# A change to a kernel

A Trainium2 kernel in raw Bass. Each change is traced through the code before it is run; then its result is given, and at the end why.

## The inputs

From the reference program:

~~~python
kernel_name = 'mk_gnn_resnorm_d4_gnn_r8_260f5a'
~~~

The reference program's inputs, by name, type and shape:

~~~text
x: float32 [1250, 512]
src: int32 [21250]
dst: int32 [21250]
edge_attr_4: float32 [21250, 4]
edge_attr_8: float32 [21250, 8]
L0_gnn_W_gat: float32 [512, 512]
L0_gnn_att_src: float32 [8, 64]
L0_gnn_att_dst: float32 [8, 64]
L0_gnn_gat_bias: float32 [512]
L0_gnn_bn_gamma: float32 [512]
L0_gnn_bn_beta: float32 [512]
L0_gnn_W_skip: float32 [512, 512]
L0_gnn_b_skip: float32 [512]
L1_gnn_W_up0: float32 [128, 128]
L1_gnn_W_up1: float32 [128, 128]
L1_gnn_W_mlp1: float32 [8, 64]
L1_gnn_W_mlp2: float32 [64, 64]
L1_gnn_W_mlp3: float32 [64, 64]
L1_gnn_W_mlp4: float32 [64, 512]
L1_gnn_W_out0: float32 [256, 128]
L1_gnn_W_out1: float32 [256, 128]
L2_gnn_W: float32 [512, 512]
L2_gnn_a: float32 [1024, 1]
L2_gnn_base_w: float32 [512, 512]
L2_gnn_spline_w: float32 [512, 512, 8]
L3_gnn_w: float32 [512, 1024]
~~~

## The kernel

This version passes the check below. Parts that the changes do not touch are left out, as marked.

~~~python
import numpy as np
import concourse.bass as bass
from concourse import mybir
from contextlib import ExitStack
N, D, E = 1250, 512, 21250
H, C = 8, 64
MUL, HID = 128, 64
NP, NB = 125, 10
KT = D // 128
EC = E // NP
GT = 4
GS = GT * 128
# ... lines 13 to 15 left out
R_DL, R_SRCF, R_SRCI, R_Y, R_F = 0, 1, 2, 4, 8
# ... lines 17 to 22 left out
NSPL = 8
# ... lines 24 to 47 left out
SB4 = (1, 2, 7, 6)
assert E // (EXACT + 1) <= MAXBIG
assert NB % WR == 0 and G % 4 == 0
HB = NB // 2
# ... lines 52 to 74 left out
def build(nc, a, out):
# ... lines 76 to 83 left out
    with ctx:
# ... lines 85 to 98 left out
        z_rows = dram("z_rows", (2 * N, D))
# ... lines 100 to 104 left out
        cnt_s = sb("cnt_s", [NP, NB, N], u16)
# ... lines 106 to 123 left out
        outdeg, big, keep = (sb(name, [NP, NB]) for name in ("outdeg", "big", "keep"))
# ... lines 125 to 172 left out
        rows4 = cnt_s[:, 2:4, :].rearrange("p a n -> p (a n)").bitcast(f32)
        blk_i, dl_i = at(12520, [NP, EC], i32), at(12790, [NP, EC], i32)
        blk_e = at(12700, [NP, EC], f16)
        mask_e = cnt_s[:].rearrange("p b n -> p (b n)")[:, 0:NDB * EC].rearrange("p (b e) -> p b e", b=NDB)
# ... lines 177 to 198 left out
        tile_oh = cnt_s[:].rearrange("p b n -> p (b n)")[:, 4 * N:4 * N + SBUFS * PR * 2 * NT].bitcast(f16)\
# ... lines 200 to 261 left out
        cen = sb("cen", [128, NSPL])
# ... lines 263 to 265 left out
        cnt50 = nc.alloc_sbuf_tensor_at("cnt50", [128, NB, N], f32r, offset=arena_at + 4 * 4328)
        z_hi = nc.alloc_sbuf_tensor_at("z_hi", [128, NB, D], f32r, offset=arena_at + 4 * 18896)
# ... lines 268 to 339 left out
        s_p3_ok = sem("s_p3_ok")
# ... lines 341 to 370 left out
        s_sp_free = sem("s_sp_free")
# ... lines 372 to 413 left out
        s_z_cp = sem("s_z_cp")
        s_zlo_ok = sem("s_zlo_ok")
        s_big_ok = sem("s_big_ok")
        s_big_ps = sem("s_big_ps")
        s_cntrow_out = sem("s_cntrow_out")
        s_zrow_out = sem("s_zrow_out")
        s_bigrow_in = sem("s_bigrow_in")
# ... lines 421 to 462 left out
        def _(sp):
# ... lines 464 to 521 left out
            sp.dma_start(w_o1, kview(a["L1_gnn_W_out1"])).then_inc(s_w1_in, 16)
            sp.dma_start(w_l2, kview(a["L2_gnn_W"])).then_inc(s_wl2_in, 16)
            sp.dma_start(a2r[:], a["L2_gnn_a"].rearrange("(r p) k -> r (p k)", p=128)).then_inc(s_wl2_in, 16)
            def load_h3(pair, par):
                sp.dma_start(h3[:, par, :], h3_rows[bass.ds(pair, 1), :, :].rearrange("q p n -> (q p) n"))\
                  .then_inc(s_h3_in0 if par == 0 else s_h3_in1, 16)
            def load_recs(pair, par):
                sp.dma_start(gld[:, par, :], recs.rearrange("(p i t) k -> i p (t k)", i=NDG, t=TP)
                             [bass.ds(pair, 1), :, :].rearrange("i p k -> (i p) k"))\
                  .then_inc(s_gld_in0 if par == 0 else s_gld_in1, 16)
            for par in range(2):
                load_recs(par, par)
                load_h3(par, par)
            for b in range(NB):
                sp.wait_ge(s_xup_cp, b + 1)
                sp.dma_start(xup[b * NP:(b + 1) * NP, :], xup_st[:, b % 2, :]).then_inc(s_xup_out0 if b % 2 == 0 else s_xup_out1, 16)
            with sp.Fori(0, G // 4 - 1) as i:
                for par in range(2):
                    sp.wait_ge(s_gidx_ok, i * 2 + (par + 1))
                    load_recs(i * 2 + (par + 2), par)
                    sp.wait_ge(s_tpw_ps, i * (2 * TP) + TP * (par + 1))
                    load_h3(i * 2 + (par + 2), par)
            sp.wait_ge(s_p2_ok, 2 * NB)
            spl = a["spline_wT"].rearrange("q (k p) n -> q p k n", p=128)
            def spline_weights(q, slot):
                sp.dma_start(w_sp[:, slot, :].rearrange("p (k n) -> p k n", k=KT),
                             spl[bass.ds(q, 1), :, :, :].rearrange("q p k n -> (q p) k n"))\
                  .then_inc(s_wsp_in0 if slot == 0 else s_wsp_in1, 16)
            spline_weights(0, 1)
            sp.wait_ge(s_psum_ok, NB)
            sp.dma_start(base_w.rearrange("p (k n) -> p k n", k=KT), kview(a["base_wT"])).then_inc(s_wl2_in, 16)
            spline_weights(1, 0)
            sp.dma_start(cnt_rows.rearrange("(b p) n -> p b n", p=NP), cnt_s[:]).then_inc(s_cntrow_out, 16)
            with sp.Fori(0, NSPL // 2 - 1) as i:
                for par in range(2):
                    sp.wait_ge(s_sp_free, i * 2 + (par + 3))
                    spline_weights(i * 2 + (par + 2), 1 - par)
            with sp.Fori(0, NSPL // 2) as i:
                for par in range(2):
                    sp.wait_ge(s_sp_free, i * 2 + (NSPL + par + 1))
                    spline_weights(i * 2 + par, 1 - par)
            wl3 = a["w_l3T"].rearrange("(q k p) n -> q p k n", p=128, q=2)
            sp.wait_ge(s_silu_ok, 3)
            sp.wait_ge(s_sv_ok, 2 * NSPL)
            sp.dma_start(w_near, wl3[1]).then_inc(s_wl2_in, 16)
            sp.wait_ge(s_basis_ok, 2 * NSPL)
            sp.wait_ge(s_wl2_in, 64)
            sp.dma_start(w_self, wl3[0]).then_inc(s_wl2_in, 16)
            for b in range(NB):
                sp.wait_ge(s_z_cp, b + 1)
                sp.dma_start(z_rows[b * NP:(b + 1) * NP, :], z_hi[:NP, b, :].bitcast(f32)).then_inc(s_zrow_out, 16)
                sp.wait_ge(s_zlo_ok, b + 1)
                sp.dma_start(z_rows[N + b * NP:N + (b + 1) * NP, :], z_lo[:NP, b, :].bitcast(f32)).then_inc(s_zrow_out, 16)
            for b in range(NB):
                sp.wait_ge(s_x_ok, 3 * NB + b + 1)
                sp.dma_start(out[b * NP:(b + 1) * NP, :], x_sb[:, b, :]).then_inc(s_out_done, 16)
            sp.wait_ge(s_out_done, 16 * NB)
        @block.gpsimd
        def _(pool):
            pool.memset(upper[:], 1.0)
            pool.memset(ident[:], 0.0)
            pool.memset(ones[:], 1.0)
            pool.memset(epsc[:], EPS)
            pool.memset(w_m1[:], 0.0)
            pool.memset(att_d, 0.0)
            pool.memset(b_rows, 0.0)
            pool.memset(w_m2[:], 0.0)
            pool.memset(w_m3[:], 0.0).then_inc(s_wdiag_zero, 1)
            pool.memset(wa[:], 0.0)
            pool.memset(wa2[:], 0.0)
            for r in range(4):
                pool.memset(w64[:, r:r + 1], float(64 ** r))
            for r in range(WP):
                pool.memset(w32[:, r:r + 1], float(32 ** r))
            pool.memset(gidx[:], 0).then_inc(s_const0, 1)
            pool.iota(iota_src[:], pattern=[[1, N]], base=0, channel_multiplier=0, allow_small_or_imprecise_dtypes=True)
            pool.iota(iota_dst[:], pattern=[[1, NP]], base=0, channel_multiplier=0, allow_small_or_imprecise_dtypes=True)
            pool.iota(iota2[:].rearrange("p (c t) -> p c t", t=2), pattern=[[1, NT], [0, 2]], base=0, channel_multiplier=0,
                      allow_small_or_imprecise_dtypes=True)
            pool.iota(cen[:], pattern=[[1, NSPL]], base=0, channel_multiplier=0, allow_small_or_imprecise_dtypes=True)
            pool.iota(node_no[:], pattern=[[NP, NB]], base=0, channel_multiplier=1, allow_small_or_imprecise_dtypes=True)
            pool.wait_ge(s_const0, 1)
            pool.affine_select(out=upper[:], in_=upper[:], compare_op=ALU.is_gt, fill=0.0, base=0,
                               pattern=[[1, 128]], channel_multiplier=-1)
            pool.affine_select(out=ident[:], in_=ident[:], compare_op=ALU.not_equal, fill=1.0, base=0,
                               pattern=[[-1, 128]], channel_multiplier=1).then_inc(s_consts, 1)
            pool.wait_ge(s_recs_clear, 16 * NQ)
            pool.wait_ge(s_rec_ok, 1)
            for c in range(EC):
                j, sent = c // SB, s_scattered0 if (c // SB) % 2 == 0 else s_scattered1
                if c % SB == 0 and j >= 2:
                    pool.wait_ge(sent, 16 * SB * (j // 2))
                    pool.nop(nofuse=True)
                pool.indirect_dma_start(out=recs, out_offset=bass.IndirectOffsetOnAxis(pos[:, c:c + 1], 0),
                                        in_=rec[:, c, :], in_offset=None).then_inc(sent, 16)
            for h in range(HROWS + 2, H):
                pool.wait_ge(s_asb_free, h + 1)
                pool.nop(nofuse=True)
                pool.dma_start(as_b[:, h % 2, :], as_rows[h:h + 1, :].to_broadcast([NP, N]))\
                    .then_inc(s_asb_in1 if h == HROWS + 2 else s_asb_in2, 16)
# ... lines 622 to 626 left out
                for q in range(2):
                    pool.dma_start(den_rows[bass.ds(i * 2 + q, 1), :], drow[q * C:q * C + 1, :]).then_inc(s_den_io, 16)
                pool.wait_ge(s_den_io, i * 96 + 32)
                pool.nop(nofuse=True)
                pool.dma_start(dcol[:], den_rows[bass.ds(i * 2, 2), :].rearrange("h (p j) -> p h j", p=NP)).then_inc(s_den_io, 16)
                pool.wait_ge(s_rrow_ok, i + 1)
                pool.nop(nofuse=True)
                pool.dma_start(rec_rows[bass.ds(i * 2, 2), :].rearrange("h (p j) -> p h j", p=NP), rcol[:]).then_inc(s_den_io, 16)
                pool.wait_ge(s_den_io, i * 96 + 64)
                pool.wait_ge(s_norm_ok, i + 1)
                pool.nop(nofuse=True)
                for q in range(2):
                    pool.dma_start(rrow[q * C:(q + 1) * C, :], rec_rows[bass.ds(i * 2 + q, 1), :].to_broadcast([C, N]))\
                        .then_inc(s_den_io, 16)
            pool.wait_ge(s_head_free, H + 1)
            pool.nop(nofuse=True)
            pool.dma_start(den_rows[H - 2:H - 1, :], drow[0:1, :]).then_inc(s_den_io, 16)
            pool.wait_ge(s_den_io, DEN_IO + 16)
            pool.nop(nofuse=True)
            pool.dma_start(dcol[:, 0, :], den_rows[H - 2:H - 1, :].rearrange("h (p j) -> p (h j)", p=NP)).then_inc(s_den_io, 16)
            pool.wait_ge(s_rrow_ok, H // 2)
            pool.nop(nofuse=True)
            pool.dma_start(rec_rows[H - 2:H - 1, :].rearrange("h (p j) -> p (h j)", p=NP), rcol[:, 0, :]).then_inc(s_den_io, 16)
            pool.wait_ge(s_den_io, DEN_IO + 48)
            pool.wait_ge(s_norm_ok, H // 2)
            pool.nop(nofuse=True)
            pool.dma_start(rrow[0:C, :], rec_rows[H - 2:H - 1, :].to_broadcast([C, N])).then_inc(s_den_io, 16)
            pool.wait_ge(s_pv_done, WR + H * NB)
            pool.memset(acc, 0.0).then_inc(s_acc_zero, 1)
            with pool.Fori(0, G // 4) as i:
                for par in range(2):
                    pool.wait_ge(s_gld_in0 if par == 0 else s_gld_in1, i * 16 + 16)
                    pool.nop(nofuse=True)
                    g3 = gld[:, par, :]
                    pool.wait_ge(s_sel_ok, i * (2 * TP) + (TP * par + TP))
                    pool.nop(nofuse=True)
                    pool.tensor_copy(gidx[:, par, :], g3.bitcast(u32).rearrange("p (t k) -> p t k", k=RW)[:, :, R_SRCI])
                    pool.tensor_copy(gslot[:, par, :], g3).then_inc(s_gidx_ok, 1)
                    pool.wait_ge(s_gidx_ok, i * 2 + (par + 1))
                    if par == 0:
                        pool.wait_ge(s_xup_out0, 16 * NB // 2)
                        pool.wait_ge(s_xup_out1, 16 * NB // 2)
                    pool.nop(nofuse=True)
                    for m in range(TP):
                        if m % 2 == 0:
                            pool.wait_ge(s_prod_ok, i * (2 * TP) + (TP * par + m + 2))
                            pool.nop(nofuse=True)
# ... lines 674 to 683 stand in the diff
            pool.indirect_dma_start(out=big_row, out_offset=None, in_=cnt_rows,
                                    in_offset=bass.IndirectOffsetOnAxis(bidx_c[:, 0:1], 0)).then_inc(s_bigrow_in, 16)
            pool.wait_ge(s_zrow_out, 16 * 2 * NB)
            pool.nop(nofuse=True)
            pool.indirect_dma_start(out=big_zrow, out_offset=None, in_=z_rows,
                                    in_offset=bass.IndirectOffsetOnAxis(bidx_z[:, 0:1], 0)).then_inc(s_bigrow_in, 16)
        @block.tensor
        def _(pe):
            t = nc.tensor
            def uv_transposes(src, nr, done, b0):
                for b in range(NB):
                    ins = t.transpose(PS[:nr, b0 + b // 4, (b % 4) * NP:(b % 4 + 1) * NP], src[:, b, 0:nr], ident[:NP, :NP])
                ins.then_inc(done, 1)
            pe.wait_ge(s_consts, 1)
            pe.wait_ge(s_tot_ok, 1)
            t.matmul(PS[:NP, 1, 0:NDB], upper[:NP, :NP], tot_e[:], start=True, stop=True)
            t.matmul(PS[:, 1, 64:64 + NDB], ones[:NP, 0:128], tot_e[:], start=True, stop=True).then_inc(s_order_ps, 1)
            def count_order():
                pe.wait_ge(s_tot_ok, 2)
                t.matmul(PS[:NP, 0, 0:NBK], upper[:NP, :NP], tot, start=True, stop=True)
                t.matmul(PS[:, 0, 32:32 + NBK], ones[:NP, 0:128], tot, start=True, stop=True).then_inc(s_order_ps, 1)
            def sort_batch(j):
                pe.wait_ge(s_sort_ok, j + 1)
                pe.wait_ge(s_lane_cp, j + 1)
                for n in range(SB):
                    r, e = (j % SBUFS) * PR + n // 2, n % 2
                    for q, lane in enumerate((lane_src, lane_dl)):
                        ins = t.matmul(PS[:, q, 0:NT], lane[:, r, :, e], tile_oh[:, r, :, e],
                                       start=(j == 0 and n == 0), stop=(j == ROUNDS - 1 and n == SB - 1))
                ins.then_inc(s_order_ps, 1)
            def x_block(b):
                if b % HB == 0:
                    pe.wait_ge(s_x_in if b == 0 else s_x_in1, 16)
                if b >= 2:
                    pe.wait_ge(s_xt_cp, b - 1)
                for k in range(KT):
                    ins = t.transpose(PS[:, 4 + b % 2, k * 128:k * 128 + NP], x_sb[:, b, k * 128:(k + 1) * 128], ident[:NP, :NP])
                ins.then_inc(s_xt_ps, 1)
            def node_block(b, w, done, copied):
                if b >= 2:
                    pe.wait_ge(copied, b - 1)
                for k in range(KT):
                    ins = t.matmul(PS[:NP, 6 + b % 2, :], xT[:, k, b * NP:(b + 1) * NP], w[:, k, :], start=(k == 0), stop=(k == KT - 1))
                ins.then_inc(done, 1)
            def quad_rows(w, xt, q, bank, done):
                n0, n1 = q * 512, min(N, (q + 1) * 512)
# ... lines 730 to 1128 left out
            def spline_step(half, i, par):
                slot = 1 - par
                pe.wait_ge(s_wsp_in0 if slot == 0 else s_wsp_in1, i * 16 + 16 * (4 * half + 1))
                pe.wait_ge(s_basis_ok, i * 2 + (NSPL * half + par + 1))
# ... lines 1133 to 1135 left out
                ins.then_inc(s_sp_free, 1)
# ... lines 1137 to 1143 left out
            ins.then_inc(s_sp_free, 1)
            with pe.Fori(0, NSPL // 2) as i:
# ... lines 1146 to 1153 left out
            for i in range(NSPL // 2):
                for par in range(2):
                    spline_step(1, i, par)
                    if 2 * i + par == NSPL - 2:
                        pe.wait_ge(s_big_ok, 1)
                        t.matmul(PS[:NP, 0, 0:NB], upper[:NP, :NP], big[:], start=True, stop=True)
                        t.matmul(PS[:NP, 0, 16:16 + NB], ones[:NP, 0:NP], big[:], start=True, stop=True).then_inc(s_big_ps, 1)
            def x3_transposes(b):
                pe.wait_ge(s_x_ok, 2 * NB + b + 1)
                if b >= 2:
                    pe.wait_ge(s_xt_cp, 3 * NB + b - 1)
                for k in range(KT):
                    ins = t.transpose(PS[:, 1 + b % 2, k * 128:k * 128 + NP], x_sb[:, b, k * 128:(k + 1) * 128], ident[:NP, :NP])
                ins.then_inc(s_xt_ps, 1)
            x3_transposes(0)
            x3_transposes(1)
            pe.wait_ge(s_big_ok, 2)
            for q in range(2):
                ins = t.matmul(PS[:, 0, 32 + q:33 + q], blist[:, q, :], ones[:NP, 0:1],
                               start=True, stop=True)
            ins.then_inc(s_big_ps, 1)
            for c in range(NB):
                pe.wait_ge(s_xt_cp, 3 * NB + c + 1)
                if c == 0:
                    pe.wait_ge(s_wl2_in, 64)
                if c < HB:
                    pe.wait_ge(s_y2_cp, HB + c + 1)
                if c == HB:
                    pe.wait_ge(s_big_ok, 3)
                if c >= len(ZB):
                    pe.wait_ge(s_zlo_ok, c - len(ZB) + 1)
                for k in range(KT):
                    ins = t.matmul(PS[:NP, ZB[c % len(ZB)], :], xT3[:, k, c * NP:(c + 1) * NP], w_near[:, k, :],
                                   start=(k == 0), stop=(k == KT - 1))
                ins.then_inc(s_z_ps, 1)
                if c + 2 < NB:
                    x3_transposes(c + 2)
            def self_part(b):
                if b >= len(SB4):
                    pe.wait_ge(s_y3_cp, b - len(SB4) + 1)
                for k in range(KT):
                    t.matmul(PS[:NP, SB4[b % len(SB4)], :], xT3[:, k, b * NP:(b + 1) * NP], w_self[:, k, :],
                             start=(k == 0), stop=(k == KT - 1))
            def near_part(b):
                if b >= 2:
                    pe.wait_ge(s_y3_cp, b - 1)
                for k in range(NB):
                    if b == 0:
                        pe.wait_ge(s_p3_ok, k + 1)
                    for z, first in ((z_hi, k == 0), (z_lo, False)):
                        t.matmul(PS[:NP, 3 * (b % 2), :], cnt50[:NP, k, b * NP:(b + 1) * NP], z[:NP, k, :], start=first, stop=False)
                if b == 0:
                    pe.wait_ge(s_big_ok, 4)
                    pe.wait_ge(s_z_cp, NB + 1)
                t.matmul(PS[:NP, 3 * (b % 2), :], big_cnt[:, b * NP:(b + 1) * NP], big_z[:], start=False, stop=True).then_inc(s_y3_ps, 1)
            pe.wait_ge(s_wl2_in, 80)
            pe.wait_ge(s_zlo_ok, HB + 1)
            for b in range(len(SB4) - 1):
                self_part(b)
            pe.wait_ge(s_zlo_ok, NB)
            for b in range(NB):
                near_part(b)
                if b + len(SB4) - 1 < NB:
                    self_part(b + len(SB4) - 1)
        @block.scalar
        def _(act):
            A = nc.scalar.activation
            act.dma_start(x_sb[:, 0:HB, :], a["x"].rearrange("(b p) n -> p b n", p=NP)[:, 0:HB, :]).then_inc(s_x_in, 16)
            act.dma_start(w_gat, kview(a["L0_gnn_W_gat"])).then_inc(s_w0_in, 16)
            def ln_sqrt(layer, b):
                act.wait_ge(s_ln_var, (layer - 1) * NB + b + 1)
                A(rstd[:, b:b + 1], mv[:, b, 1:2], ACT.Sqrt, bias=epsc[:NP, :]).then_inc(s_ln_sd, 1)
            def evac_T(dst, done, copied, banks, n0, layer, then):
                if layer:
                    ln_sqrt(layer, 0)
                for b in range(NB):
                    if layer and b + 1 < NB:
                        ln_sqrt(layer, b + 1)
                    act.wait_ge(done, n0 + b + 1)
                    A(dst[:, :, b * NP:(b + 1) * NP],
                      PS[:, banks[b % 2], :].rearrange("p (k n) -> p k n", k=KT)[:, :, 0:NP], ACT.Copy).then_inc(copied, 1)
                    if then and b >= 1:
                        then(b - 1)
                if then:
                    then(NB - 1)
            def evac_uv(dst, nr, b0, ok, done):
                act.wait_ge(done, 1)
                for q in range(3):
                    n0, n1 = q * 4 * NP, min(N, (q + 1) * 4 * NP)
                    ins = A(dst[:, n0:n1], PS[:nr, b0 + q, 0:n1 - n0], ACT.Copy)
                ins.then_inc(ok, 1)
            def scale_lanes(j):
                act.wait_ge(s_lane_ok, j + 1)
                if j >= SBUFS:
                    act.wait_ge(s_order_ps, 3 + j - SBUFS)
                for n in range(SB):
                    r, e, c = (j % SBUFS) * PR + n // 2, n % 2, j * SB + n
                    ins = A(lane_dl[:, r, :, e], lane_oh[:, r, :, e], ACT.Copy, scale=dl1[:, c:c + 1])
                ins.then_inc(s_lane_cp, 1)
            def gat_out(b):
                act.wait_ge(s_h_ps, b + 1)
                A(h_sb[:, b, :], PS[:NP, 6 + b % 2, :], ACT.Copy).then_inc(s_h_cp, 1)
            def w_transposed(c):
                act.wait_ge(s_wt_ps, c + 1)
                A(wgT[:, c, :], PS[:, 2 + c % 2, :], ACT.Copy).then_inc(s_wa_cp, 1)
            for b in range(NB):
                act.wait_ge(s_xt_ps, b + 1)
                A(xT[:, :, b * NP:(b + 1) * NP],
                  PS[:, 4 + b % 2, :].rearrange("p (k n) -> p k n", k=KT)[:, :, 0:NP], ACT.Copy).then_inc(s_xt_cp, 1)
            for b in range(HB):
                gat_out(b)
            for c in range(KT):
# ... lines 1266 to 1268 left out
            A(wa[:, :, 0:2 * H], PS[:, 2, 0:KT * 2 * H].rearrange("p (k n) -> p k n", k=KT), ACT.Copy).then_inc(s_wa_cp, 1)
            for b in range(HB, NB - 2):
                gat_out(b)
            def quad_out(q, bank):
                n0, n1 = q * 512, min(N, (q + 1) * 512)
                act.wait_ge(s_r4_ps, q + 1)
                A(rows4[:, n0:n1], PS[:NP, bank, 0:n1 - n0], ACT.Copy).then_inc(s_r4_cp, 1)
            def rows_out(q):
                n0, n1 = q * 512, min(N, (q + 1) * 512)
                act.wait_ge(s_rows_ps, q + 1)
                A(rows16[:, n0:n1], PS[:2 * H, 2 + q % 2, 0:n1 - n0], ACT.Copy).then_inc(s_rows_cp, 1)
# ... lines 1280 to 1293 left out
            def counts_out(n):
# ... lines 1295 to 1298 left out
                A(cnt_ev[:, n % 3, :], psv, ACT.Copy).then_inc(s_cnt_left, 1)
            def skip_out(b):
                act.wait_ge(s_skip_ps, b + 1)
                A(x_sb[:, b, :], PS[:NP, 6 + b % 2, :], ACT.Copy).then_inc(s_skip_cp, 1)
            for n in range(NPAIR):
                counts_out(n)
                if n == 1:
                    act.wait_ge(s_cols_ps, 1)
                    A(sc[:].rearrange("p b n -> p (b n)"), PS[:NP, 6, 0:NB * 2 * H], ACT.Copy).then_inc(s_cols_cp, 1)
# ... lines 1308 to 1310 left out
            def cast_counts(b):
                if b >= 2:
                    act.wait_ge(s_cntt_ps, 3 * (b - 1))
                A(cnt_f[:, b % 2, :], cd[:, b, :], ACT.Copy).then_inc(s_cntf_ok, 1)
            act.wait_ge(s_cnt_flushed, NPAIR)
            cast_counts(0)
            for b in range(NB):
                if b + 1 < NB:
                    cast_counts(b + 1)
                for q in range(3):
                    u, j0, j1 = 3 * b + q, 4 * q, min(NB, 4 * q + 4)
                    act.wait_ge(s_cntt_ps, u + 1)
                    A(cnt_s[:, j0:j1, b * NP:(b + 1) * NP],
                      PS[:NP, 6 + u % 2, 0:(j1 - j0) * NP].rearrange("p (j n) -> p j n", n=NP), ACT.Copy).then_inc(s_cnts_cp, 1)
# ... lines 1325 to 1331 left out
            def feat_in(blk):
# ... lines 1333 to 1336 left out
                A(fT[:, blk % 2, 0:w], PS[:, 0, 0:w], ACT.Copy).then_inc(s_ft_cp, 1)
            def silu1(m):
                w, s = width(m // 2) * 128, 2 * m % 4
                act.wait_ge(s_mlp_ps, max(mm_no[1, 2 * m + 1], mm_no[2, 2 * m - 3] if m >= 2 else 0))
                A(hid1[:, s:s + 2, 0:w], PS[:, s:s + 2, 0:w], ACT.Silu, scale=sc0).then_inc(s_hid_ok, 1)
            def silu2(m):
                w = width(m // 2) * 128
                act.wait_ge(s_mlp_ps, max(mm_no[2, 2 * m + 1], mm_no[3, 2 * m - 3] if m >= 2 else 0))
                A(hid2_of[m % 2][:, :, 0:w], PS[:, 4:6, 0:w], ACT.Silu, scale=sc1).then_inc(s_hid_ok, 1)
            def silu3(m):
# ... lines 1347 to 1351 left out
                A(hid3[:, s:s + 2, 0:w], PS[:, 6:8, 0:w], ACT.Silu, scale=sc1).then_inc(s_hid_ok, 1)
# ... lines 1353 to 1366 left out
            def rows_in(dst, n):
                for q in range(2):
                    for c in range(3):
                        n0, n1 = c * 4 * NP, min(N, (c + 1) * 4 * NP)
                        act.wait_ge(s_uvt2_ps, n + 3 * q + c + 1)
                        A(dst[:, q, n0:n1], PS[:NP, 3 * q + c, 0:n1 - n0], ACT.Copy).then_inc(s_uv2_in, 1)
            for par in range(2):
                A(hs[:, :, par * 2 * C:par * 2 * C + C], h_sb.rearrange("p b (h c) -> p b h c", h=H)[:, :, par, :], ACT.Copy)\
                    .then_inc(s_hs_ok, 1)
            A(expw[:], epsc[0:1, 0:1], ACT.Exp, scale=0.0)
# ... lines 1377 to 1380 left out
            def evac_head(h, i, par, last=False):
# ... lines 1382 to 1386 left out
                ins = A(drow[num:num + 1, :], pv[den:den + 1, :], ACT.Copy)
                if last:
                    ins.then_inc(s_head_free, 1)
                A(OT[num:num + C, bass.ds(i, 1), :].rearrange("p a n -> p (a n)"), pv[num:num + C, :], ACT.Copy)\
                    .then_inc(s_head_free, 1)
            h5 = h_sb.rearrange("p b (h c) -> p b h c", h=H)
            def next_features(h, par):
                act.wait_ge(s_pv_done, h * NB + WR)
                c0 = (1 - par) * 2 * C
                A(hs[:, :, c0:c0 + C], h5[:, :, bass.ds(h + 1, 1), :].rearrange("p b h c -> p b (h c)"), ACT.Copy)\
# ... lines 1397 to 1413 left out
            def gelu(k, n0):
                o_k = OT[:, k, n0:n0 + N // 2]
                return A(o_k, o_k, ACT.Gelu, scale=scl1[:, k:k + 1], bias=shf1[:, k:k + 1])
# ... lines 1417 to 1427 left out
            def xup_out(b):
# ... lines 1429 to 1431 left out
                A(xup_st[:, b % 2, :], PS[:NP, 2 + b % 2, :], ACT.Copy, scale=float(MUL) ** -0.5).then_inc(s_xup_cp, 1)
                if b == 3:
                    act.wait_ge(s_wt_ps, KT + 2)
                    A(a2[:].rearrange("p q t -> p (q t)"), PS[:, 1, 0:2 * KT], ACT.Copy).then_inc(s_wa_cp, 1)
                if 4 <= b < 4 + KT:
                    act.wait_ge(s_wt_ps, KT + (b - 4) + 3)
                    A(w2T[:, b - 4, :], PS[:, b % 2, :], ACT.Copy).then_inc(s_wa_cp, 1)
            evac_T(xT1, s_xt_ps, s_xt_cp, (4, 5), NB, 1, xup_out)
            act.wait_ge(s_wt_ps, 2 * KT + 3)
            A(wa2[:, :, 0:2], PS[:, 5, 0:KT * 2].rearrange("p (k n) -> p k n", k=KT), ACT.Copy).then_inc(s_wa_cp, 1)
            act.wait_ge(s_w1_in, 16 * 6)
            A(w_o0[:, 1, :], w_o0[:, 1, :], ACT.Copy, scale=3.0 ** -0.5).then_inc(s_wo_ok, 1)
            def scaled_onehots(m, par, n, n4):
# ... lines 1445 to 1448 left out
                for y in range(4):
                    ins = A(sel4[:, s, y * DB:(y + 1) * DB], eq4[:, m // 4, s * DB:(s + 1) * DB], ACT.Copy,
                            scale=gslot[:, par, c + R_Y + y:c + R_Y + y + 1])
# ... lines 1452 to 1456 left out
            def x2_in(b):
                act.wait_ge(s_xt_ps, 2 * NB + b + 1)
                A(xT2[:, :, b * NP:(b + 1) * NP],
                  PS[:, 6 + b % 2, :].rearrange("p (k n) -> p k n", k=KT)[:, :, 0:NP], ACT.Copy).then_inc(s_xt_cp, 1)
            m5 = msgT.rearrange("p (h j) (b n) -> p h j b n", h=2, n=DB)
            def msg_in(b):
                for h in range(2):
                    act.wait_ge(s_mt_ps, 2 * b + h + 1)
                    A(m5[:, h, :, 4 * b:4 * b + 4, :].rearrange("p j b n -> p b j n"),
                      PS[:, 2 * (b % 2) + h, :].rearrange("p (b j n) -> p b j n", b=4, n=DB), ACT.Copy).then_inc(s_mt_cp, 1)
# ... lines 1467 to 1475 left out
            for q in range(3):
                n0, n1 = q * 512, min(N, (q + 1) * 512)
                act.wait_ge(s_r4_ps, 4 + q)
                A(rows4b[:, n0:n1], PS[:, q, 0:n1 - n0], ACT.Copy).then_inc(s_r4_cp, 1)
            for q in range(3):
                n0, n1 = q * 512, min(N, (q + 1) * 512)
                act.wait_ge(s_st_ps, q + 1)
                A(st_b[:, n0:n1], PS[:NP, 3 + q, 0:n1 - n0], ACT.Copy).then_inc(s_st_ok, 1)
            act.wait_ge(s_cols_ps, 2)
            A(sc[:, :, 0:2], PS[:NP, 6, 0:NB * 2].rearrange("p (b n) -> p b n", n=2), ACT.Copy).then_inc(s_cols_cp, 1)
            HW = HB * NP
            def half_rows(hf):
                for q in range(2):
                    for c in range(2):
                        n0, n1 = hf * HW + c * 4 * NP, hf * HW + min(HB, 4 * (c + 1)) * NP
                        act.wait_ge(s_uvt2_ps, 6 + 4 * hf + 2 * q + c + 1)
                        A(UV2[:, q, n0:n1], PS[:NP, 4 * hf + 2 * q + c, 0:n1 - n0], ACT.Copy).then_inc(s_uv2_in, 1)
            half_rows(0)
            for u in range(2 * NB):
                act.wait_ge(s_t2_ok, u + 1)
                if u >= 2:
                    act.wait_ge(s_p2_ok, u - 1)
                A(e2[:, u % 2, :], t2[:, u % 2, :], ACT.Exp, bias=c2[:, 0, u % NB:u % NB + 1]).then_inc(s_e2_ok, 1)
                if u == 2:
                    half_rows(1)
            for hf in range(2):
                for f in range(2):
                    b0 = 4 * hf + 2 * f
                    act.wait_ge(s_l2_agg, 2 * hf + f + 1)
                    A(aggT[:, f, hf * HW:(hf + 1) * HW], PS[:, b0:b0 + 2, :].rearrange("p a n -> p (a n)")[:, 0:HW], ACT.Copy)\
                        .then_inc(s_l2_cp, 1)
            act.wait_ge(s_l2_agg, 6)
            A(aggT[:, 2, :], PS[:, 0:3, :].rearrange("p a n -> p (a n)")[:, 0:N], ACT.Copy).then_inc(s_l2_cp, 1)
            def as3(v):
                return v.rearrange("p (k n) -> p k n", k=KT)
            for half in range(2):
                av = aggT[:, :, half * HW:(half + 1) * HW]
                if half == 0:
                    act.wait_ge(s_aggT_ok, KT - 1)
                    A(as3(silu_at[0])[:, 0:KT - 1, :], av[:, 0:KT - 1, :], ACT.Silu).then_inc(s_silu_ok, 1)
                    act.wait_ge(s_aggT_ok, KT)
                    A(as3(silu_at[0])[:, KT - 1, :], av[:, KT - 1, :], ACT.Silu).then_inc(s_silu_ok, 1)
                else:
                    act.wait_ge(s_aggT_ok, KT + 1)
                    A(as3(silu_at[1]), av, ACT.Silu).then_inc(s_silu_ok, 1)
                with act.Fori(0, NSPL // 2) as i:
                    for par in range(2):
                        act.wait_ge(s_cslot_ok, i * 2 + (8 * half + par + 1))
                        A(as3(sv), av, ACT.Abs, scale=KAPPA / STEP, bias=cslot[:, par:par + 1]).then_inc(s_sv_ok, 1)
                        act.wait_ge(s_sa_ok, i * 4 + (16 * half + 2 * par + 1))
                        A(sa2, sa, ACT.Square).then_inc(s_sq2_ok, 1)
                        act.wait_ge(s_sa_ok, i * 4 + (16 * half + 2 * par + 2))
                        A(sb2, sbb, ACT.Square).then_inc(s_sq2_ok, 1)
# ... lines 1529 to 1534 stand in the diff
                  PS[:, 1 + b % 2, :].rearrange("p (k n) -> p k n", k=KT)[:, :, 0:NP], ACT.Copy).then_inc(s_xt_cp, 1)
            for b in range(HB):
                ln_sqrt(3, b)
            for b in range(NB):
                x3_in(b)
                for c in ((HB,), (HB + 1, HB + 2), (HB + 3, HB + 4))[b] if b < 3 else ():
# ... lines 1541 to 1547 stand in the diff
                ln_sqrt(4, b)
        @block.vector
        def _(dve):
            v = nc.vector
            ch = Chain(dve, s_dve_chain)
            link = ch.link
            v.memset(empty, 0.0).then_inc(s_empty_ok, 1)
            dve.wait_ge(s_empty_ok, 1)
            v.memset(empty[:, :, 0:1], -1.0).then_inc(s_empty_ok, 1)
            v.memset(blk, 0.0)
            dve.wait_ge(s_dst_in, 16)
            v.tensor_scalar(blk_i, dsti, DB.bit_length() - 1, None, ALU.arith_shift_right)
            link(v.tensor_scalar(dl_i, dsti, DB - 1, None, ALU.bitwise_and))
            link(v.tensor_copy(blk_e, blk_i))
            for b in range(NDB):
                ins = v.tensor_scalar(mask_e[:, b, :], blk_e, float(b), None, ALU.is_equal)
            link(ins)
            link(v.tensor_tensor_scan(cum_e.rearrange("p b e -> p (b e)"), mask_e.rearrange("p b e -> p (b e)"),
                                      mask_e.rearrange("p b e -> p (b e)"), 0.0, ALU.add, ALU.max))
            v.tensor_copy(tot_e[:, 0:1], cum_e[:, 0, EC - 1:EC])
            v.tensor_tensor(tot_e[:, 1:NDB], cum_e[:, 1:NDB, EC - 1], cum_e[:, 0:NDB - 1, EC - 1], ALU.subtract).then_inc(s_tot_ok, 1)
            dve.wait_ge(s_rec_in, 48)
            v.tensor_copy(rec[:, :, R_DL], dl_i)
            v.tensor_copy(rec[:, :, R_SRCF], srci)
            v.tensor_copy(rec[:, :, R_SRCI].bitcast(i32), srci)
            v.memset(rec[:, :, 3], 0.0)
            v.tensor_copy(rec[:, :, R_Y:R_Y + 4], a4)
            link(v.tensor_copy(rec[:, :, R_F:R_F + 8], a8))
            dve.wait_ge(s_order_ps, 1)
            link(v.tensor_scalar(ngi_e[:], PS[:, 1, 64:64 + NDB], 127.0, None, ALU.add))
            link(v.tensor_scalar(ngi_e[:], ngi_e[:], 7, None, ALU.arith_shift_right))
            link(v.tensor_copy(ngf_e[:], ngi_e[:]))
            dve.wait_ge(s_consts, 1)
            link(v.tensor_tensor_scan(gend_e[:], ones[:, :NDB], ngf_e[:], 0.0, ALU.mult, ALU.add))
            link(v.tensor_tensor(gbase_e[:], gend_e[:], ngf_e[:], ALU.subtract))
            link(v.tensor_scalar(ngf_e[:], gbase_e[:], 128.0, -1.0, ALU.mult, ALU.add))
            link(v.tensor_tensor(ngf_e[:NP, 1:NDB], ngf_e[:NP, 1:NDB], cum_e[:, 0:NDB - 1, EC - 1], ALU.subtract))
            v.tensor_tensor(base_e[:], PS[:NP, 1, 0:NDB], ngf_e[:NP], ALU.add).then_inc(s_order_cp, 1)
            dve.wait_ge(s_order_cp, 1)
            link(v.tensor_copy(pair_e[:], base_e[:].unsqueeze(2).to_broadcast([NP, NDB, 2])))
            val_s = val_e.bitcast(i16)
            def as_pairs(w):
                return w.rearrange("p b (e t) -> p b e t", t=2)
            link(v.tensor_tensor(as_pairs(val_s), as_pairs(cum_e), pair_e[:].unsqueeze(2).to_broadcast([NP, NDB, EC // 2, 2]),
                                 ALU.add))
            link(v.tensor_tensor(val_s, val_s, mask_e, ALU.mult))
            m = NDB
# ... lines 1595 to 1725 left out
            for h in range(H):
# ... lines 1727 to 1735 left out
                for b in range(NB):
                    (link if b == NB - 1 else ch.trail)(
                         v.tensor_tensor_reduce(out=junk[:, b % 2, :], in0=nomask[:, b, :], in1=row, scale=1.0,
# ... lines 1739 to 1787 left out
            def dve_head(h, i, par, last=False, rec=None):
                for sblk in range(NB):
# ... lines 1790 to 1794 left out
                    p_tile(wt[:, sblk % WR, :], wt[:, sblk % WR, :], cnt_s[:, sblk, :], s_p_ok)
# ... lines 1796 to 1873 left out
            for b in range(NB):
                d = cnt_s[:, b, b * NP:(b + 1) * NP]
# ... lines 1876 to 1936 left out
            link(v.tensor_scalar(nomask2, cnt_s[:], 0.0, NEG, ALU.is_equal, ALU.mult))
# ... lines 1938 to 1940 left out
            def half_terms(hf):
                bs = slice(hf * HB, (hf + 1) * HB)
                for b in range(hf * HB, (hf + 1) * HB):
                    (link if b % HB in (0, HB - 1) else ch.trail)(
                         v.tensor_tensor_reduce(out=junk2[:, b % 2, :], in0=nomask2[:, b, :], in1=st_b, scale=1.0, scalar=NEG,
# ... lines 1946 to 1958 left out
            dve.sem_inc(s_sp_free, 1)
# ... lines 1960 to 1992 left out
            def basis_step(half, i, par):
# ... lines 1994 to 2002 left out
                dve.wait_ge(s_sp_free, i * 2 + (8 * half + par + 1))
# ... lines 2004 to 2011 left out
            with dve.Fori(0, NSPL // 2) as i:
# ... lines 2013 to 2015 left out
            ch.leave(NSPL // 2)
            for i in range(NSPL // 2):
                for par in range(2):
                    basis_step(1, i, par)
                    n = 2 * i + par
                    if 1 <= n <= HB:
                        ks = slice(2 * (n - 1), 2 * n)
                        ins = v.tensor_reduce(outdeg[:, ks], cnt_s[:, ks, :], X, ALU.add)
                        if n == HB:
                            link(ins)
                            v.tensor_scalar(keep[:], outdeg[:], float(EXACT), None, ALU.is_le)
                            v.tensor_scalar(big[:], outdeg[:], float(EXACT), None, ALU.is_gt).then_inc(s_big_ok, 1)
                    if i == 0 and par == 0:
                        dve.wait_ge(s_sp_free, NSPL + 2)
# ... lines 2030 to 2032 left out
            for b in range(HB + 1):
                if b < HB:
                    ln_stats(b)
                if b >= 1:
                    scale3(b - 1)
            def list_big():
                dve.wait_ge(s_big_ps, 1)
                v.memset(blist[:], 0.0)
                link(v.tensor_copy(btot[:], PS[:NP, 0, 16:16 + NB]))
                link(v.tensor_tensor_scan(bend[:], ones[:NP, :NB], btot[:], 0.0, ALU.mult, ALU.add))
                link(v.tensor_tensor(bslot[:], bend[:], btot[:], ALU.subtract))
                link(v.tensor_tensor(bslot[:], bslot[:], PS[:NP, 0, 0:NB], ALU.add))
                link(v.tensor_tensor(bsel[:], bslot[:].unsqueeze(2).to_broadcast([NP, NB, MAXBIG]),
                                     iota_dst[:NP, 0:MAXBIG].unsqueeze(1).to_broadcast([NP, NB, MAXBIG]), ALU.is_equal))
                link(v.tensor_tensor(bsel[:], bsel[:], big[:].unsqueeze(2).to_broadcast([NP, NB, MAXBIG]), ALU.mult))
                link(v.tensor_tensor(bnode[:], bsel[:], node_no[:].unsqueeze(2).to_broadcast([NP, NB, MAXBIG]), ALU.mult))
                v.tensor_reduce(bred[:, 0, :], bnode[:].rearrange("p k r -> p r k"), X, ALU.add)
                link(v.tensor_reduce(bred[:, 1, :], bsel[:].rearrange("p k r -> p r k"), X, ALU.add))
                v.tensor_copy(blist[:].rearrange("p q (g r) -> p q g r", g=4)[:, :, :, 0:MAXBIG],
                              bred[:].unsqueeze(2).to_broadcast([NP, 2, 4, MAXBIG])).then_inc(s_big_ok, 1)
            def index_big():
                dve.wait_ge(s_big_ps, 2)
                v.tensor_copy(bidx_c[:], PS[:, 0, 32:33])
                for g in range(4):
                    r = slice(32 * g, 32 * g + 32)
                    v.tensor_scalar(bidx_z[r], PS[r, 0, 32:33], float(N * (g % 2)), None, ALU.add)
                v.tensor_copy(bvalid[:], PS[:, 0, 33:34]).then_inc(s_big_ok, 1)
            def rows_big():
                dve.wait_ge(s_bigrow_in, 16)
                dve.wait_ge(s_big_ok, 3)
                v.tensor_scalar(big_row[0:64], big_row[0:64], 0x7F80, None, ALU.bitwise_and)
                link(v.tensor_scalar(big_row[64:128], big_row[64:128], 0x7F, None, ALU.bitwise_and))
                v.tensor_scalar(big_cnt[:], big_row, bvalid[:], None, ALU.mult).then_inc(s_big_ok, 1)
            def z_low(b):
                dve.wait_ge(s_z_cp, b + 1)
                v.tensor_tensor(z_lo[:NP, b, :], PS[:NP, ZB[b % len(ZB)], :], z_hi[:NP, b, :], ALU.subtract).then_inc(s_zlo_ok, 1)
            list_big()
            dve.wait_ge(s_sp_free, 2 * NSPL + 2)
            for b in range(HB, NB + 1):
                if b < NB:
                    add3(b)
                    dve.wait_ge(s_y2_cp, b + 1)
                    ln_stats(b)
                if b > HB:
                    scale3(b - 1)
            dve.wait_ge(s_x_ok, 3 * NB)
            index_big()
            link(v.tensor_scalar(deg[:], deg[:], 1.0, None, ALU.max))
# ... lines 2081 to 2088 stand in the diff
                dve.wait_ge(s_fin_ok, 2 * b + 1)
                v.tensor_tensor(fin[:, b % 2, :], fin[:, b % 2, :], PS[:NP, SB4[b % len(SB4)], :], ALU.add).then_inc(s_fin_ok, 1)
                dve.wait_ge(s_fin_ok, 2 * b + 2)
                v.scalar_tensor_tensor(x_sb[:, b, :], fin[:, b % 2, :], 0.0, x_sb[:, b, :], ALU.max, ALU.add).then_inc(s_y3_cp, 1)
                dve.wait_ge(s_y3_cp, b + 1)
            layernorm(4, add4)
_INS = ("x", "src", "dst", "edge_attr_4", "edge_attr_8", "L0_gnn_W_gat", "L0_gnn_att_src", "L0_gnn_att_dst",
        "L0_gnn_gat_bias", "L0_gnn_bn_gamma", "L0_gnn_bn_beta", "L0_gnn_W_skip", "L0_gnn_b_skip",
        "L1_gnn_W_up0", "L1_gnn_W_up1", "L1_gnn_W_mlp1", "L1_gnn_W_mlp2", "L1_gnn_W_mlp3", "L1_gnn_W_mlp4",
        "L1_gnn_W_out0", "L1_gnn_W_out1", "L2_gnn_W", "L2_gnn_a")
def kernel(**inputs):
    import numpy as _np
    import concourse.bacc as _bacc
    from concourse import mybir as _mybir
    from concourse.bass_utils import run_bass_kernel_spmd as _run
    nc = _bacc.Bacc("TRN2", target_bir_lowering=False, num_devices=1)
    laid = {name: _np.asarray(inputs[name]) for name in _INS}
    for name in ("L0_gnn_gat_bias", "L0_gnn_bn_gamma", "L0_gnn_bn_beta"):
        laid[name] = laid[name].reshape(KT, 128).T
    laid["L1_gnn_W_mlp4"] = laid["L1_gnn_W_mlp4"].reshape(HID, 4, MUL)[:, [0, 2, 1, 3], :].reshape(HID, 4 * MUL)
    laid["base_wT"] = _np.asarray(inputs["L2_gnn_base_w"]).T
    laid["spline_wT"] = _np.asarray(inputs["L2_gnn_spline_w"]).transpose(2, 1, 0)
    laid["w_l3T"] = _np.asarray(inputs["L3_gnn_w"]).T
    arrays, args = {}, {}
    for name, v in laid.items():
        v = _np.ascontiguousarray(v)
        arrays[f"in_{name}"] = v
        args[name] = nc.dram_tensor(f"in_{name}", v.shape, _mybir.dt.from_np(v.dtype), kind="ExternalInput").ap()
    out = nc.dram_tensor("out", (N, D), _mybir.dt.float32, kind="ExternalOutput").ap()
    build(nc, args, out)
    r = _run(nc, [arrays], core_ids=[0])
    return r.results[0]["out"]
~~~

## The check

Each version is built for the chip and then run in the instruction-level simulator with its race detector on. The run must end, and the outputs must be finite and agree with the reference within bounds. A version can fail by a data race, a semaphore race, a deadlock, NaN or inf, wrong values, a read of memory that it has not written, or a refusal by the build. The simulator fills memory that was never written with NaN and refuses most reads of bytes that still belong to an earlier tile.

## Change 1, to the kernel above

~~~diff
--- before.py
+++ after.py
@@ -674,10 +674,6 @@
                         pool.indirect_dma_start(out=ring[:, m, :], out_offset=None, in_=xup,
                                                 in_offset=bass.IndirectOffsetOnAxis(gidx[:, par, m:m + 1], 0))\
                             .then_inc(s_gath[m], 16)
-            pool.wait_ge(s_sp_free, 2 + 2 * NSPL)
-            pool.wait_ge(s_big_ok, 1)
-            for k in range(NB):
-                pool.tensor_scalar(cnt50[:NP, k, :], cnt_s[:, k, :], keep[:, k:k + 1], None, ALU.mult).then_inc(s_p3_ok, 1)
             pool.wait_ge(s_big_ok, 3)
             pool.wait_ge(s_cntrow_out, 16)
             pool.nop(nofuse=True)
@@ -1529,6 +1525,8 @@
             def z_out(b):
                 act.wait_ge(s_z_ps, b + 1)
                 A(z_hi[:NP, b, :], PS[:NP, ZB[b % len(ZB)], :], ACT.Copy).then_inc(s_z_cp, 1)
+            def kept_counts(k):
+                A(cnt50[:NP, k, :], cnt_s[:, k, :], ACT.Copy, scale=keep[:, k:k + 1]).then_inc(s_p3_ok, 1)
             def x3_in(b):
                 act.wait_ge(s_xt_ps, 3 * NB + b + 1)
                 A(xT3[:, :, b * NP:(b + 1) * NP],
@@ -1541,7 +1539,14 @@
                     ln_sqrt(3, c)
                 if b >= 1:
                     z_out(b - 1)
+                if b == 3:
+                    act.wait_ge(s_sp_free, 2 + 2 * NSPL)
+                    act.wait_ge(s_big_ok, 1)
+                if b >= 3:
+                    kept_counts(b - 3)
             z_out(NB - 1)
+            for k in range(NB - 3, NB):
+                kept_counts(k)
             act.wait_ge(s_bigrow_in, 32)
             A(big_z[:], big_zrow, ACT.Copy).then_inc(s_z_cp, 1)
             for b in range(NB):
@@ -2081,8 +2086,7 @@
             link(v.reciprocal(deg[:], deg[:]))
             for b in range(NB):
                 z_low(b)
-                if b == HB:
-                    rows_big()
+            rows_big()
             def add4(b):
                 dve.wait_ge(s_y3_ps, b + 1)
                 v.tensor_scalar(fin[:, b % 2, :], PS[:NP, 3 * (b % 2), :], deg[:, b:b + 1], None, ALU.mult).then_inc(s_fin_ok, 1)
~~~

### Trace

1. The hunks in order.
 - Pool: the waits `s_sp_free` 18 and `s_big_ok` 1 and ten `tensor_scalar` writes of `cnt50` with ten `s_p3_ok` increments are removed.
 - ACT: `kept_counts(k)` is added, a Copy from `cnt_s[:, k, :]` to `cnt50[:NP, k, :]` with scale `keep[:, k:k + 1]`, incrementing `s_p3_ok`.
 - ACT block loop: the two waits enter at b == 3; `kept_counts(b - 3)` runs for b = 3..9, and k = 7, 8, 9 follow `z_out(NB - 1)`.
 - DVE: `rows_big()` moves from inside the `z_low` loop at b == 5 to after it. It touches `s_bigrow_in`, `s_big_ok`, `big_row`, `big_cnt`.

2. Is the new ACT operation legal? ScalarE reads and writes SBUF and takes a per-partition scale of 125 values, with `keep` declared `[NP, NB]`. Input is `cnt_s` u16, output f32r, both SBUF. The Trainium skill's ScalarE page gives `func(scale * in + bias)`, and with Copy this is count times 0 or 1, the value the Pool multiply gave. Legal and equal in value.

3. Are the bytes ready and free? `keep` is written by DVE just before `big`, whose `.then_inc(s_big_ok, 1)` follows on the same queue. ACT waits for 1 before `kept_counts(0)`. `cnt50` starts 4*4328 bytes into the arena and spans 12500 words, ending at word 16828; `z_hi` starts at 18896, so `z_out` does not overlap it. Earlier owners of those bytes were guarded by `s_sp_free` 18, and ACT repeats that wait before its first write. The remaining arena layout is left out. The printed guard is preserved.

4. Can ACT deadlock at b == 3? `x3_in(3)` has already needed `s_xt_ps` 34, produced by PE after its last `spline_step`. `s_sp_free` reaches 18 from one DVE `sem_inc`, one printed PE increment outside the steps, and 16 steps, all before those transposes. `s_big_ok` 1 comes in DVE's second basis loop at n == 5, earlier again. Neither wait depends on a later ACT action. No cycle.

5. Does PE receive `s_p3_ok`? For b = 0, `near_part` waits for k + 1, k = 0..9. ACT gives increments 1..7 in loop trips 3..9 and 8..10 after `z_out(9)`. The later ACT wait `s_bigrow_in` 32 needs DMAs fed by `s_zlo_ok`, which depends on `s_z_cp` 10, already incremented by then. All ten arrive.

6. What did the removed Pool waits protect? Pool next waits for `s_big_ok` 3, from `index_big`. DVE reaches that after `dve.wait_ge(s_sp_free, 2 * NSPL + 2)`, so both removed thresholds are implied. The first gather can start before ACT finishes reading `cnt_s`, but its printed source is `cnt_rows` in DRAM, finished by `s_cntrow_out` 16. The address of `big_row` is left out, so no overlap is claimed.

7. Does moving `rows_big` starve anyone? PE at c == 5 needs only `s_big_ok` 3, which `index_big` gives before the `z_low` loop. `s_big_ok` 4 is awaited in `near_part(0)`, after `s_zlo_ok` 10. `z_low(9)` does not depend on `rows_big`. Hence `rows_big` runs and raises 4; no hang from this.

8. Which increments can satisfy its first wait? The line is `dve.wait_ge(s_bigrow_in, 16)`. Two Pool gathers increment this semaphore by 16: the first writes `big_row`, the second writes `big_zrow`. Between them Pool waits `s_zrow_out` 320, and does not wait for `s_bigrow_in`.

9. The old order by hand. DVE ran `z_low(0)`..`z_low(5)`, then `rows_big`, then `z_low(6)`..`z_low(9)`. While DVE stood at the wait, `s_zlo_ok` was 6. SP's z loop needs `s_zlo_ok` 10 for its last store, so `s_zrow_out` could not reach 320. The second gather could not be issued, and only the first gather could bring `s_bigrow_in` to 16. The position at b == 5 was thus an ordering edge.

10. The new order by hand. DVE finishes `z_low(9)`, so `s_zlo_ok` is 10, and proceeds to the wait. SP can meanwhile issue the last store, `s_zrow_out` reaches 320, and Pool issues the second gather. Nothing makes that gather wait for DVE to pass the 16 threshold. If the first gather is still outstanding, for example with 10 of its engine increments present, 6 increments from the second satisfy the wait.

11. Does queue order rescue it? Both gathers are on the Pool queue, but the Trainium skill's DMA page says DMAs are not ordered across the 16 engines and that two in flight on one semaphore can let a threshold pass before the first has fully landed. `s_cntrow_out` and `s_zrow_out` track other transfers, not the first gather. ACT's wait for 32 is sound because it needs both. DVE's wait for 16 is not.

12. What would follow? After the wait DVE masks `big_row[0:64]` and `big_row[64:128]` in place. If the wait passed on the second gather's increments, that access would not be ordered after the first gather's write, a data race as consequence. The ambiguous wait is the cause. In ordinary timing the first gather likely lands long before, so finite values could well be right.

13. Weighing: the operand, the `cnt50` guard and the progress checks close. The remaining fault is that the relocated `rows_big` loses the edge holding back the second increment of `s_bigrow_in`. The lack of ordering exists on every schedule, even when timing hides it, and a race detector should meet it at that semaphore before or along with the dependent `big_row` access. The forecast is a semaphore race.

Verdict before the run: it fails with a semaphore race (chance of passing: 12 in 100).

### Result

The version failed with a semaphore race.

~~~text
SemaphoreRace: Pool (I-1179) increments semaphore 245:s_bigrow_in from 16 to 32 and is not ordered after DVE (I-10627)'s wait for it >= 16, which can be met by Pool (I-1174) (incremented it to 16) and also by this update: on hardware the wait may pass after either.
~~~

## Trying a fix

Steps 8 to 11 found this: Pool's I-1179 is the second gather, I-1174 the first, and DVE's I-10627 the wait for 16 on s_bigrow_in in the relocated rows_big. The wait must count both gathers; 32, as ACT uses, does so and keeps the move.

~~~diff
--- before.py
+++ after.py
@@ -2064,5 +2064,5 @@
                 v.tensor_copy(bvalid[:], PS[:, 0, 33:34]).then_inc(s_big_ok, 1)
             def rows_big():
-                dve.wait_ge(s_bigrow_in, 16)
+                dve.wait_ge(s_bigrow_in, 32)
                 dve.wait_ge(s_big_ok, 3)
                 v.tensor_scalar(big_row[0:64], big_row[0:64], 0x7F80, None, ALU.bitwise_and)
~~~

At 32 both gathers have landed, and no later printed increment exists to be miscounted. The second gather needs s_zrow_out 320, whose last store needs z_low(9), which now precedes rows_big on DVE, so the longer wait closes no cycle. The remaining risk is the left-out address of big_row: if it lies over cnt_s, the first gather could race with ACT's kept_counts. That looks less likely than a pass. Chance of passing: 83 in 100.

The patched version passed the check.

The run confirms that the shared count was the fault and that the longer wait closes no cycle, though the patched version was not run on a chip. It cures the fault but adds more order than needed: `rows_big` now also waits for `big_zrow`, which it never touches, giving up that overlap. A Pool wait for 16 before the second gather would also do, so DVE's wait need not count both gathers, as the try said it must. The forecast's `big_row` overlap was a guess.

## Why change 1 failed

The deciding rule comes from the message: an update that a wait did not count, and that could also meet it, races when it is ordered neither after that wait nor after the updates that the wait counted. Before the change, four `z_low` calls behind `rows_big` kept `s_zrow_out` below 320. On the chip the result can be wrong: by the Trainium skill's DMA page, increments of two DMAs in flight can fill a threshold early, so DVE could mask stale `big_row` bytes (not run).

The trace in hindsight. The forecast was right. Steps 8 to 10 decided it: two 16s on one semaphore, a wait for 16, and the lost hold at `s_zlo_ok` 6 against the 10 needed.

Step 7 overstates with "PE at c == 5 needs only `s_big_ok` 3". PE also waits there for `s_xt_cp` 36, and for `s_zlo_ok` if `len(ZB)` is at most 5; `ZB` is left out. DVE's `z_low` calls do not wait for `rows_big`, so its conclusion stands.

Step 3 leans on an arena layout that is left out; step 6 rightly claims nothing of the `big_row` address. Step 4 takes 16 spline steps although part of PE's first loop is left out. Step 12's landing time is a guess, and the data race it names was not reported.

To carry over. When a wait for part of a shared semaphore's total, or work around it, is moved, check that each increment the wait does not count is still ordered after the wait or after the increments that it counts. Here the hold was the waiting engine's own unfinished `z_low` work.
